# A change to a kernel

A Trainium2 kernel in raw Bass. Each change is traced through the code before it is run; then its result is given, and at the end why.

## The inputs

From the reference program:

~~~python
kernel_name = 'mk_conv_preact_d1_conv_nchw384_624409'
_drawn_inputs = setup_inputs
def setup_inputs(seed: int = 0):
    np.random.seed(seed)
    _w = jnp.asarray
    def _rec_inputs():
        import jax
        import jax.numpy as jnp
        _gk = jax.random.key(seed)
        x = -0.0001476 + 0.9999 * jax.random.normal(jax.random.fold_in(_gk, 1), (32, 384, 56, 56), jnp.float32)
        return x
    x = _rec_inputs()
    def _L0_conv_setup():
        import jax, jax.numpy as jnp
        import numpy as np
        B, C, H, W = (32, 384, 56, 56)
        key = jax.random.key(seed)
        k1, k2, k3 = jax.random.split(key, 3)
        x = jax.random.normal(k1, (B, C, H, W), dtype=jnp.float32)
        weight = jax.random.normal(k2, (C, 1, H, 1), dtype=jnp.float32) * 0.02
        bias = jax.random.normal(k3, (C,), dtype=jnp.float32)
        return {'x': x, 'weight': weight, 'bias': bias}
    _L0_conv_all = _L0_conv_setup()
    _L0_conv_in = {k: v for k, v in _L0_conv_all.items() if k in ('weight', 'bias', )}
    del _L0_conv_all
    return {
        "x": x,
        "L0_conv_weight": _L0_conv_in["weight"],
        "L0_conv_bias": _L0_conv_in["bias"],
    }
def setup_inputs(seed=0):
    import zlib
    import numpy as np
    out = dict(_drawn_inputs(seed))
    spreads = {}
    factors = {}
    for name, (base, spread) in spreads.items():
        noise = np.random.default_rng([zlib.crc32(name.encode()), seed]).standard_normal(out[name].shape)
        drawn = base * np.exp(spread * noise) if base else spread * noise
        out[name] = jnp.asarray(drawn.astype(out[name].dtype))
    for name, factor in factors.items():
        out[name] = (out[name] * factor).astype(out[name].dtype)
    return out
~~~

## The kernel

This version passes the check below.

~~~python
import itertools
from contextlib import ExitStack
import concourse.bass as bass
from concourse import mybir
ALU = mybir.AluOpType
ACT = mybir.ActivationFunctionType
AXIS = mybir.AxisListType
F32 = mybir.dt.float32
B, C, H, W = 32, 384, 56, 56
GROUPS = 32
CG = C // GROUPS
EPS = 1e-5
PAR = 2
P = 128
SIDE = P // PAR
QUARTER = SIDE // 2
LANES = ((4, 5, 6, 3), (0, 1, 2, 3))
SHARED = 3
SPARE_ROWS = ((3, QUARTER), (P - QUARTER + 3, P))
DATA = PAR * H
PIECES = ((0, P, 2, 0), (1, P, 4, 64), (35, 99, 4, 96))
WIDE = (3, P, 4)
WIDE_ROWS = 32
WIDE_SLOTS = (0, 1)
BP = 8
HALVES = 2
CH = CG // HALVES
ROW = CH * W
FREE = BP * ROW
N = BP * W
UNITS = GROUPS * B // (PAR * BP)
PER_GROUP = UNITS // GROUPS
COUNT = CG * H * W
SUBS = HALVES * BP * 2
BLOCK = SIDE * CG
TAPS = PAR * BLOCK
XS = 6
NS = 2
RS = 4
BANKS = 6
KEEP = 4
LEAD_STATS = 3
LEAD_COEF = 2
LEAD_NORM = 1
DVE_CH = (0, 2, 4, 6, 8, 10)
ACT_CH = (1, 3, 5, 7, 9, 11)
def row_of(i):
    q, g, j = i // QUARTER, i % QUARTER // 4, i % 4
    return 8 * LANES[q][j] + g
def is_data(p):
    return not (p % 4 == 3 and any(a <= p < b for a, b in SPARE_ROWS))
def through(channels, u, c):
    return u * len(channels) + sum(k <= c for k in channels)
def build(nc, x, wide, taps, bias, out):
    with ExitStack() as ctx:
        def sb(name, shape):
            return ctx.enter_context(nc.sbuf_tensor(name, shape, F32))
        def psum(name, shape):
            return ctx.enter_context(nc.psum_tensor(name, shape, F32))
        def sem(name):
            return ctx.enter_context(nc.semaphore(name))
        xt = sb("xt", [P, XS, HALVES, FREE])
        xn = sb("xn", [P, NS, HALVES, FREE])
        kept = sb("kept", [P, KEEP, N])
        runs = sb("runs", [P, 2, TAPS])
        bias_all = sb("bias_all", [P, C])
        neg_mean = sb("neg_mean", [P, P])
        avg = sb("avg", [P, P])
        avg_dev = sb("avg_dev", [P, P])
        eps = sb("eps", [P, 1])
        warm = sb("warm", [P, 1])
        three_halves = sb("three_halves", [P, BP])
        st = sb("st", [P, RS, HALVES, BP, 6])
        mpart = sb("mpart", [P, BP, 2])
        msum = sb("msum", [P, RS, BP])
        nmean = sb("nmean", [P, RS, BP])
        dev = sb("dev", [P, RS, SUBS])
        var = sb("var", [P, RS, BP])
        std = sb("std", [P, RS, BP])
        r0 = sb("r0", [P, RS, BP])
        hv = sb("hv", [P, BP])
        newt = sb("newt", [P, BP])
        rstd = sb("rstd", [P, RS, BP])
        shift = sb("shift", [P, RS, BP])
        conv = [psum(f"conv{p}", [P, 512]) for p in range(BANKS)]
        p_mean = psum("p_mean", [P, 512])
        p_var = psum("p_var", [P, 512])
        slot_zeroed = [sem(f"slot_zeroed{s}") for s in range(XS)]
        x_loaded = [[sem(f"x_loaded{s}_{h}") for h in range(HALVES)] for s in range(XS)]
        out_stored = [[sem(f"out_stored{s}_{h}") for h in range(HALVES)] for s in range(XS)]
        taps_loaded = [sem(f"taps_loaded{s}") for s in range(2)]
        bias_loaded = sem("bias_loaded")
        consts_set = sem("consts_set")
        runs_zeroed = sem("runs_zeroed")
        taps_laid = sem("taps_laid")
        pool_link = sem("pool_link")
        stats_ready = sem("stats_ready")
        msum_ready = sem("msum_ready")
        mean_ready = sem("mean_ready")
        nmean_ready = sem("nmean_ready")
        dev_ready = sem("dev_ready")
        pvar_ready = sem("pvar_ready")
        var_ready = sem("var_ready")
        std_ready = sem("std_ready")
        r0_ready = sem("r0_ready")
        coef_ready = sem("coef_ready")
        norm_ready = sem("norm_ready")
        conv_ready = sem("conv_ready")
        dve_taken = sem("dve_taken")
        act_evicted = sem("act_evicted")
        pool_added = sem("pool_added")
        def channel_of(tile, slot, c):
            half = tile[0:P, slot, c // CH, :].rearrange("k (b c w) -> k b c w", b=BP, c=CH)
            return half[:, :, c % CH, :]
        def bias_of(u, c):
            k = u // PER_GROUP * CG + c
            return bias_all[:, k:k + 1]
        def kept_of(u, c):
            return kept[:, (through(ACT_CH, u, c) - 1) % KEEP, :].rearrange("k (b w) -> k b w", b=BP)
        def bank(c):
            return conv[c % BANKS][:, 0:N]
        def bank_bw(c):
            return bank(c).rearrange("k (b w) -> k b w", b=BP)
        block = ctx.enter_context(nc.Block())
        @block.sync
        def _(sp):
            def load(n, h):
                if n >= UNITS:
                    return
                slot = n % XS
                if n >= XS:
                    sp.wait_ge(out_stored[slot][h], 16 * len(PIECES) * (n // XS))
                for a, b, step, row in PIECES[:2]:
                    sp.dma_start(xt[a:b:step, slot, h, :], x[n, row:row + len(range(a, b, step)), h, :]
                                 ).then_inc(x_loaded[slot][h], 16)
                if n in WIDE_SLOTS:
                    a, b, step = WIDE
                    sp.dma_start(xt[a:b:step, slot, h, :], wide[n, :, h, :]).then_inc(x_loaded[slot][h], 16)
                else:
                    a, b, step, row = PIECES[2]
                    sp.dma_start(xt[a:b:step, slot, h, :], x[n, row:DATA, h, :]).then_inc(x_loaded[slot][h], 16)
            def load_taps(g):
                sp.dma_start(runs[0:SIDE, g % 2, 0:BLOCK], taps[g]).then_inc(taps_loaded[g % 2], 16)
            def store(u, h):
                last = (h + 1) * CH - 1
                sp.wait_ge(dve_taken, through(DVE_CH, u, last))
                sp.wait_ge(pool_added, through(ACT_CH, u, last))
                for a, b, step, row in PIECES:
                    sp.dma_start(out[u, row:row + len(range(a, b, step)), h, :], xt[a:b:step, u % XS, h, :]
                                 ).then_inc(out_stored[u % XS][h], 16)
            for h in range(HALVES):
                load(0, h)
            for h in range(HALVES):
                load(1, h)
            sp.wait_ge(runs_zeroed, 1)
            load_taps(0)
            sp.dma_start(bias_all[:], bias).then_inc(bias_loaded, 16)
            for n in range(2, XS):
                sp.wait_ge(slot_zeroed[n], 1)
                for h in range(HALVES):
                    load(n, h)
                if n == 3:
                    load_taps(1)
            for u in range(UNITS):
                for h in range(HALVES):
                    store(u, h)
                    g = u // PER_GROUP + 2
                    if h == 1 and u % PER_GROUP == PER_GROUP - 1 and g < GROUPS:
                        load_taps(g)
                    if u >= 1:
                        load(u - 1 + XS, h)
            for s in range(XS):
                for h in range(HALVES):
                    sp.wait_ge(out_stored[s][h], 16 * len(PIECES) * len(range(s, UNITS, XS)))
        @block.gpsimd
        def _(pool):
            link = itertools.count(1)
            def chained(ins):
                ins.then_inc(pool_link, 1)
                pool.wait_ge(pool_link, next(link))
            part = 1.0 / (H * SUBS // BP)
            for m, value in ((neg_mean, -part), (avg, 1.0 / COUNT), (avg_dev, part)):
                chained(nc.gpsimd.memset(m[:], 0.0))
                for par in range(PAR):
                    side = slice(par * SIDE, (par + 1) * SIDE)
                    chained(nc.gpsimd.memset(m[side, side], value))
                for a, b in SPARE_ROWS:
                    chained(nc.gpsimd.memset(m[:, a:b:4], 0.0))
            nc.gpsimd.memset(three_halves[:], 1.5).then_inc(consts_set, 1)
            pool.wait_ge(consts_set, 2)
            nc.gpsimd.memset(xt[:, 4, :, :], 0.0).then_inc(slot_zeroed[4], 1)
            def add_means(n):
                r = n % RS
                pool.wait_ge(stats_ready, n + 1)
                chained(nc.gpsimd.tensor_tensor(
                    mpart[:], st[:, r, 0, :, :].rearrange("k b (e f) -> k b e f", e=2)[:, :, :, 1],
                    st[:, r, 1, :, :].rearrange("k b (e f) -> k b e f", e=2)[:, :, :, 1], ALU.add))
                nc.gpsimd.tensor_tensor(msum[:, r, :], mpart[:, :, 0], mpart[:, :, 1], ALU.add
                                        ).then_inc(msum_ready, 1)
            def deviations(n):
                r = n % RS
                pool.wait_ge(nmean_ready, n + 1)
                d = dev[:, r, :].rearrange("k (h b e) -> k h b e", h=HALVES, b=BP)
                for h in range(HALVES):
                    means = st[:, r, h, :, :].rearrange("k b (e f) -> k b e f", e=2)[:, :, :, 1]
                    nm = nmean[:, r, :].rearrange("k (b o) -> k b o", o=1).broadcast_to([P, BP, 2])
                    ins = nc.gpsimd.tensor_tensor(d[:, h], means, nm, ALU.add)
                    ins.then_inc(pool_link, 1)
                    top = next(link)
                pool.wait_ge(pool_link, top)
                nc.gpsimd.tensor_tensor(dev[:, r, :], dev[:, r, :], dev[:, r, :], ALU.mult).then_inc(dev_ready, 1)
            def newton(n):
                r = n % RS
                pool.wait_ge(var_ready, n + 1)
                chained(nc.gpsimd.tensor_scalar(hv[:], var[:, r, :], EPS, -0.5, ALU.add, ALU.mult))
                pool.wait_ge(r0_ready, n + 1)
                chained(nc.gpsimd.tensor_tensor(newt[:], r0[:, r, :], r0[:, r, :], ALU.mult))
                chained(nc.gpsimd.tensor_tensor(newt[:], newt[:], hv[:], ALU.mult))
                chained(nc.gpsimd.tensor_tensor(newt[:], newt[:], three_halves[:], ALU.add))
                chained(nc.gpsimd.tensor_tensor(rstd[:, r, :], newt[:], r0[:, r, :], ALU.mult))
                nc.gpsimd.tensor_tensor(shift[:, r, :], nmean[:, r, :], rstd[:, r, :], ALU.mult
                                        ).then_inc(coef_ready, 1)
            def add_x(u, c):
                pool.wait_ge(act_evicted, through(ACT_CH, u, c))
                cell = channel_of(xt, u % XS, c)
                nc.gpsimd.tensor_tensor(cell, cell, kept_of(u, c), ALU.add).then_inc(pool_added, 1)
            for n in range(LEAD_COEF):
                add_means(n)
                deviations(n)
                newton(n)
            add_means(LEAD_COEF)
            nc.gpsimd.memset(xt[:, 5, :, :], 0.0).then_inc(slot_zeroed[5], 1)
            for u in range(UNITS):
                n = u + LEAD_COEF
                add_x(u, ACT_CH[0])
                if n < UNITS:
                    deviations(n)
                for c in ACT_CH[1:4]:
                    add_x(u, c)
                if n < UNITS:
                    newton(n)
                add_x(u, ACT_CH[4])
                if n + 1 < UNITS:
                    add_means(n + 1)
                add_x(u, ACT_CH[5])
        @block.vector
        def _(dve):
            nc.vector.memset(eps[:], EPS).then_inc(consts_set, 1)
            nc.vector.memset(runs[:], 0.0).then_inc(runs_zeroed, 1)
            def stats(n, k0, k1):
                for k in range(k0, k1):
                    h, b = k // BP, k % BP
                    if b == 0:
                        dve.wait_ge(x_loaded[n % XS][h], 16 * len(PIECES) * (n // XS + 1))
                    ins = nc.vector.bn_stats(st[:, n % RS, h, b, :], xt[0:P, n % XS, h, b * ROW:(b + 1) * ROW])
                if k1 == HALVES * BP:
                    ins.then_inc(stats_ready, 1)
            def lay_out(g):
                dve.wait_ge(taps_loaded[g % 2], 16 * (g // 2 + 1))
                src = runs[0:SIDE, g % 2, 0:BLOCK].rearrange("k (t j c) -> k t j c", j=4, c=CG)
                dst = runs[SIDE:P, g % 2, BLOCK:TAPS].rearrange("k (t j c) -> k t j c", j=4, c=CG)
                nc.vector.tensor_copy(dst[:, :, 0:SHARED, :], src[:, :, 0:SHARED, :])
                nc.vector.tensor_copy(dst[:, 0:8, SHARED, :], src[:, 8:16, SHARED, :]).then_inc(taps_laid, 1)
            def add_vars(n):
                dve.wait_ge(pvar_ready, n + 1)
                parts = p_var[:, n % RS * SUBS:(n % RS + 1) * SUBS]
                nc.vector.tensor_reduce(var[:, n % RS, :], parts.rearrange("k (h b e) -> k b h e", h=HALVES, b=BP),
                                        AXIS.XY, ALU.add).then_inc(var_ready, 1)
            def invert(n):
                dve.wait_ge(std_ready, n + 1)
                nc.vector.reciprocal(r0[:, n % RS, :], std[:, n % RS, :]).then_inc(r0_ready, 1)
            def take(u, c):
                dve.wait_ge(conv_ready, u * CG + c + 1)
                cell = channel_of(xt, u % XS, c)
                nc.vector.scalar_tensor_tensor(out=cell, in0=bank_bw(c), scalar=bias_of(u, c), in1=cell,
                                               op0=ALU.add, op1=ALU.add).then_inc(dve_taken, 1)
            ALL = HALVES * BP
            stats(0, 0, ALL)
            stats(1, 0, ALL // 2)
            add_vars(0)
            stats(1, ALL // 2, ALL * 3 // 4)
            invert(0)
            stats(1, ALL * 3 // 4, ALL)
            lay_out(0)
            stats(2, 0, ALL // 2)
            add_vars(1)
            stats(2, ALL // 2, ALL * 3 // 4)
            invert(1)
            stats(2, ALL * 3 // 4, ALL)
            dve.wait_ge(bias_loaded, 16)
            ends = (3, 6, 8, 11, 13, 16)
            for u in range(UNITS):
                for k, c in enumerate(DVE_CH):
                    if u + LEAD_STATS < UNITS:
                        stats(u + LEAD_STATS, ends[k - 1] if k else 0, ends[k])
                    take(u, c)
                    if k == 1 and u % PER_GROUP == PER_GROUP - 1 and u + 1 < UNITS:
                        lay_out((u + 1) // PER_GROUP)
                    if u + LEAD_COEF < UNITS:
                        if k == 3:
                            add_vars(u + LEAD_COEF)
                        if k == 4:
                            invert(u + LEAD_COEF)
        @block.scalar
        def _(act):
            def negmean(n):
                act.wait_ge(mean_ready, n + 1)
                nc.scalar.copy(nmean[:, n % RS, :], p_mean[:, n % RS * BP:(n % RS + 1) * BP]
                               ).then_inc(nmean_ready, 1)
            def root(n):
                act.wait_ge(var_ready, n + 1)
                nc.scalar.activation(std[:, n % RS, :], var[:, n % RS, :], ACT.Sqrt, bias=eps[:, 0:1]
                                     ).then_inc(std_ready, 1)
            def normalize(n, b0, b1):
                if b0 == 0:
                    act.wait_ge(coef_ready, n + 1)
                    if n >= NS:
                        act.wait_ge(conv_ready, (n - NS + 1) * CG)
                for b in range(b0, b1):
                    part = slice(b * ROW, (b + 1) * ROW)
                    ins = nc.scalar.activation(xn[:, n % NS, :, part], xt[0:P, n % XS, :, part], ACT.Identity,
                                               scale=rstd[:, n % RS, b:b + 1], bias=shift[:, n % RS, b:b + 1])
                if b1 == BP:
                    ins.then_inc(norm_ready, 1)
            def evict(u, c):
                act.wait_ge(conv_ready, u * CG + c + 1)
                if through(ACT_CH, u, c) > KEEP:
                    act.wait_ge(pool_added, through(ACT_CH, u, c) - KEEP)
                nc.scalar.activation(kept_of(u, c), bank_bw(c), ACT.Identity, bias=bias_of(u, c)
                                     ).then_inc(act_evicted, 1)
            for n in (2, 3):
                nc.scalar.memzero(xt[:, n, :, :]).then_inc(slot_zeroed[n], 1)
            act.wait_ge(consts_set, 2)
            nc.scalar.activation(warm[:], eps[:], ACT.Sqrt)
            negmean(0)
            root(0)
            negmean(1)
            normalize(0, 0, 2)
            root(1)
            normalize(0, 2, BP)
            act.wait_ge(bias_loaded, 16)
            for u in range(UNITS):
                n, m = u + LEAD_NORM, u + LEAD_COEF
                if n < UNITS:
                    normalize(n, 0, 2)
                evict(u, ACT_CH[0])
                if m < UNITS:
                    negmean(m)
                if n < UNITS:
                    normalize(n, 2, 4)
                evict(u, ACT_CH[1])
                if n < UNITS:
                    normalize(n, 4, 5)
                evict(u, ACT_CH[2])
                if n < UNITS:
                    normalize(n, 5, 7)
                evict(u, ACT_CH[3])
                if m < UNITS:
                    root(m)
                if n < UNITS:
                    normalize(n, 7, BP)
                for c in ACT_CH[4:]:
                    evict(u, c)
        @block.tensor
        def _(pe):
            def mean(n):
                pe.wait_ge(msum_ready, n + 1)
                nc.tensor.matmul(p_mean[:, n % RS * BP:(n % RS + 1) * BP], neg_mean[:], msum[:, n % RS, :],
                                 start=True, stop=True).then_inc(mean_ready, 1)
            def variance(n):
                r = n % RS
                dst = p_var[:, r * SUBS:(r + 1) * SUBS]
                squares = st[:, r].rearrange("k h b (e f) -> k (h b e) f", e=2)[:, :, 2]
                pe.wait_ge(dev_ready, n + 1)
                nc.tensor.matmul(dst, avg[:], squares, start=True, stop=False)
                nc.tensor.matmul(dst, avg_dev[:], dev[:, r, :], start=False, stop=True).then_inc(pvar_ready, 1)
            def convolve(u, c):
                if c == 0:
                    pe.wait_ge(norm_ready, u + 1)
                    if u % PER_GROUP == 0:
                        pe.wait_ge(taps_laid, u // PER_GROUP + 1)
                before = u * CG + c - BANKS
                if before >= 0:
                    v, k = before // CG, before % CG
                    if k in DVE_CH:
                        pe.wait_ge(dve_taken, through(DVE_CH, v, k))
                    else:
                        pe.wait_ge(act_evicted, through(ACT_CH, v, k))
                lay = runs[:, u // PER_GROUP % 2, :].rearrange("k (m c) -> k m c", c=CG)
                nc.tensor.matmul(bank(c), lay[:, :, c], channel_of(xn, u % NS, c), start=True, stop=True
                                 ).then_inc(conv_ready, 1)
            pe.wait_ge(consts_set, 2)
            for n in range(LEAD_COEF):
                mean(n)
                variance(n)
            for u in range(UNITS):
                n = u + LEAD_COEF
                for c in range(CG):
                    convolve(u, c)
                    if n < UNITS:
                        if c == 2:
                            mean(n)
                        if c == 5:
                            variance(n)
def kernel(x, L0_conv_weight, L0_conv_bias):
    import numpy as np
    import concourse.bacc as bacc
    from concourse.bass_utils import run_bass_kernel_spmd
    x = np.asarray(x)
    rows = np.array([row_of(p % SIDE) for a, b, step, _ in PIECES for p in range(a, b, step)])
    sides = np.array([p // SIDE for a, b, step, _ in PIECES for p in range(a, b, step)])
    xs = x.reshape(PER_GROUP, BP, PAR, GROUPS, HALVES, CH, H, W).transpose(3, 0, 2, 6, 4, 1, 5, 7)
    xs = np.ascontiguousarray(xs).reshape(UNITS, PAR, H, HALVES, FREE)
    placed = xs[:, sides, rows]
    held = [is_data(p) for p in range(*WIDE)]
    wide = np.zeros((len(WIDE_SLOTS), WIDE_ROWS, HALVES, FREE), np.float32)
    wide[:, held] = placed[list(WIDE_SLOTS), PIECES[2][3]:]
    w = np.asarray(L0_conv_weight).reshape(GROUPS, CG, H)
    side_rows = np.array([row_of(i) for i in range(SIDE)])
    lag = (side_rows[:, None] - side_rows[None, :]) % H
    ws = np.take(w, lag, axis=2).transpose(0, 2, 3, 1)
    ws = np.where(np.array([is_data(i) for i in range(SIDE)])[:, None], ws, np.float32(0))
    ws = np.ascontiguousarray(ws).reshape(GROUPS, SIDE, BLOCK)
    bs = np.zeros((P, C), np.float32)
    bs[[is_data(p) for p in range(P)]] = np.asarray(L0_conv_bias)
    nc = bacc.Bacc("TRN2", target_bir_lowering=False, num_devices=1)
    arrays = {"x": placed, "wide": wide, "taps": ws, "bias": bs}
    aps = [nc.dram_tensor(k, a.shape, F32, kind="ExternalInput").ap() for k, a in arrays.items()]
    out = nc.dram_tensor("out", (UNITS, DATA, HALVES, FREE), F32, kind="ExternalOutput").ap()
    build(nc, *aps, out)
    got = run_bass_kernel_spmd(nc, [arrays], core_ids=[0]).results[0]["out"]
    y = np.empty((UNITS, PAR, H, HALVES, FREE), np.float32)
    y[:, sides, rows] = got
    got = y.reshape(GROUPS, PER_GROUP, PAR, H, HALVES, BP, CH, W).transpose(1, 5, 2, 0, 4, 6, 3, 7)
    return np.ascontiguousarray(got).reshape(B, C, H, W)
~~~

## The check

Each version is built for the chip and then run in the instruction-level simulator with its race detector on. The run must end, and the outputs must be finite and agree with the reference within bounds. A version can fail by a data race, a semaphore race, a deadlock, NaN or inf, wrong values, a read of memory that it has not written, or a refusal by the build. The simulator fills memory that was never written with NaN and refuses most reads of bytes that still belong to an earlier tile.

## Change 1, to the kernel above

~~~diff
--- before.py
+++ after.py
@@ -12,11 +12,12 @@
 EPS = 1e-5
 PAR = 2
 P = 128
-SIDE = P // PAR
-QUARTER = SIDE // 2
-LANES = ((4, 5, 6, 3), (0, 1, 2, 3))
-SHARED = 3
-SPARE_ROWS = ((3, QUARTER), (P - QUARTER + 3, P))
+QUARTER = 32
+GAP = None
+LANES = (((GAP, GAP, GAP, GAP), (0, 1, 2, GAP), (3, 4, 5, 6), (GAP, GAP, GAP, GAP)),
+         ((0, 1, 2, GAP), (GAP, GAP, GAP, 6), (GAP, GAP, GAP, GAP), (3, 4, 5, GAP)))
+EVEN = slice(QUARTER, 3 * QUARTER)
+LAST_ODD = (35, 64, 4)
 DATA = PAR * H
 PIECES = ((0, P, 2, 0), (1, P, 4, 64), (35, 99, 4, 96))
 WIDE = (3, P, 4)
@@ -32,8 +33,11 @@
 PER_GROUP = UNITS // GROUPS
 COUNT = CG * H * W
 SUBS = HALVES * BP * 2
-BLOCK = SIDE * CG
-TAPS = PAR * BLOCK
+TAPS = P * CG
+EVEN_ROWS = 2 * QUARTER
+EVEN_TAPS = EVEN_ROWS * CG
+ODD_ROWS = 8
+COPIES = 4
 XS = 6
 NS = 2
 RS = 4
@@ -44,14 +48,15 @@
 LEAD_NORM = 1
 DVE_CH = (0, 2, 4, 6, 8, 10)
 ACT_CH = (1, 3, 5, 7, 9, 11)
-def row_of(i):
-    q, g, j = i // QUARTER, i % QUARTER // 4, i % 4
-    return 8 * LANES[q][j] + g
-def is_data(p):
-    return not (p % 4 == 3 and any(a <= p < b for a, b in SPARE_ROWS))
+def place(p):
+    q, g, j = p // QUARTER, p % QUARTER // 4, p % 4
+    for par in range(PAR):
+        if LANES[par][q][j] is not GAP:
+            return par, 8 * LANES[par][q][j] + g
+    return None
 def through(channels, u, c):
     return u * len(channels) + sum(k <= c for k in channels)
-def build(nc, x, wide, taps, bias, out):
+def build(nc, x, wide, even_taps, odd_taps, bias, out):
     with ExitStack() as ctx:
         def sb(name, shape):
             return ctx.enter_context(nc.sbuf_tensor(name, shape, F32))
@@ -67,6 +72,10 @@
         neg_mean = sb("neg_mean", [P, P])
         avg = sb("avg", [P, P])
         avg_dev = sb("avg_dev", [P, P])
+        spots = sb("spots", [P, ODD_ROWS])
+        is_odd = sb("is_odd", [P, 1])
+        is_even = sb("is_even", [P, 1])
+        same = sb("same", [P, P])
         eps = sb("eps", [P, 1])
         warm = sb("warm", [P, 1])
         three_halves = sb("three_halves", [P, BP])
@@ -89,6 +98,7 @@
         x_loaded = [[sem(f"x_loaded{s}_{h}") for h in range(HALVES)] for s in range(XS)]
         out_stored = [[sem(f"out_stored{s}_{h}") for h in range(HALVES)] for s in range(XS)]
         taps_loaded = [sem(f"taps_loaded{s}") for s in range(2)]
+        odd_loaded = [sem(f"odd_loaded{s}") for s in range(2)]
         bias_loaded = sem("bias_loaded")
         consts_set = sem("consts_set")
         runs_zeroed = sem("runs_zeroed")
@@ -140,7 +150,10 @@
                     a, b, step, row = PIECES[2]
                     sp.dma_start(xt[a:b:step, slot, h, :], x[n, row:DATA, h, :]).then_inc(x_loaded[slot][h], 16)
             def load_taps(g):
-                sp.dma_start(runs[0:SIDE, g % 2, 0:BLOCK], taps[g]).then_inc(taps_loaded[g % 2], 16)
+                a, b, step = LAST_ODD
+                sp.dma_start(runs[EVEN, g % 2, QUARTER * CG:QUARTER * CG + EVEN_TAPS], even_taps[g]
+                             ).then_inc(taps_loaded[g % 2], 16)
+                sp.dma_start(runs[a:b:step, g % 2, :], odd_taps[g]).then_inc(odd_loaded[g % 2], 16)
             def store(u, h):
                 last = (h + 1) * CH - 1
                 sp.wait_ge(dve_taken, through(DVE_CH, u, last))
@@ -178,14 +191,28 @@
             def chained(ins):
                 ins.then_inc(pool_link, 1)
                 pool.wait_ge(pool_link, next(link))
+            first, _, step = LAST_ODD
+            chained(nc.gpsimd.memset(spots[:], 0.0))
+            chained(nc.gpsimd.affine_select(out=spots[:], in_=spots[:], compare_op=ALU.not_equal, fill=1.0,
+                                            base=-first, pattern=[[-step, ODD_ROWS]], channel_multiplier=1))
+            for n in (4, 2, 1):
+                chained(nc.gpsimd.tensor_tensor(spots[:, 0:n], spots[:, 0:n], spots[:, n:2 * n], ALU.add))
+            chained(nc.gpsimd.memset(is_odd[:], 1.0))
+            chained(nc.gpsimd.memset(is_odd[EVEN, :], 0.0))
+            chained(nc.gpsimd.tensor_tensor(is_odd[:], is_odd[:], spots[:, 0:1], ALU.add))
+            chained(nc.gpsimd.tensor_scalar(is_even[:], is_odd[:], -1.0, 1.0, ALU.mult, ALU.add))
+            chained(nc.gpsimd.memset(same[:], 0.0))
+            for par, flag in ((0, is_even), (1, is_odd)):
+                for q in range(4):
+                    held = [j for j in range(4) if LANES[par][q][j] is not GAP]
+                    if held:
+                        lo, width = held[0], len(held)
+                        cols = same[:, q * QUARTER:(q + 1) * QUARTER].rearrange("k (g j) -> k g j", j=4)
+                        wide_flag = flag[:].rearrange("k (g j) -> k g j", j=1).broadcast_to([P, 8, width])
+                        chained(nc.gpsimd.tensor_copy(cols[:, :, lo:lo + width], wide_flag))
             part = 1.0 / (H * SUBS // BP)
             for m, value in ((neg_mean, -part), (avg, 1.0 / COUNT), (avg_dev, part)):
-                chained(nc.gpsimd.memset(m[:], 0.0))
-                for par in range(PAR):
-                    side = slice(par * SIDE, (par + 1) * SIDE)
-                    chained(nc.gpsimd.memset(m[side, side], value))
-                for a, b in SPARE_ROWS:
-                    chained(nc.gpsimd.memset(m[:, a:b:4], 0.0))
+                chained(nc.gpsimd.tensor_scalar(m[:], same[:], value, None, ALU.mult))
             nc.gpsimd.memset(three_halves[:], 1.5).then_inc(consts_set, 1)
             pool.wait_ge(consts_set, 2)
             nc.gpsimd.memset(xt[:, 4, :, :], 0.0).then_inc(slot_zeroed[4], 1)
@@ -220,6 +247,14 @@
                 chained(nc.gpsimd.tensor_tensor(rstd[:, r, :], newt[:], r0[:, r, :], ALU.mult))
                 nc.gpsimd.tensor_tensor(shift[:, r, :], nmean[:, r, :], rstd[:, r, :], ALU.mult
                                         ).then_inc(coef_ready, 1)
+            def lay_out(g, q):
+                if q == 1:
+                    pool.wait_ge(taps_loaded[g % 2], 16 * (g // 2 + 1))
+                src = runs[q * QUARTER:(q + 1) * QUARTER, g % 2, :].rearrange("k (r t c) -> k r t c", r=4, c=4 * CG)
+                at = (0, 3)[q - 1] * QUARTER
+                dst = runs[at:at + QUARTER, g % 2, :].rearrange("k (r t c) -> k r t c", r=4, c=4 * CG)
+                nc.gpsimd.tensor_copy(dst[:, 0:4:3, :, 0:3 * CG], src[:, 1:3, :, 0:3 * CG]).then_inc(taps_laid, 1)
+                nc.gpsimd.tensor_copy(dst[:, 1, :, 3 * CG:4 * CG], src[:, 2, :, 3 * CG:4 * CG]).then_inc(taps_laid, 1)
             def add_x(u, c):
                 pool.wait_ge(act_evicted, through(ACT_CH, u, c))
                 cell = channel_of(xt, u % XS, c)
@@ -229,14 +264,22 @@
                 deviations(n)
                 newton(n)
             add_means(LEAD_COEF)
+            lay_out(0, 1)
+            lay_out(0, 2)
             nc.gpsimd.memset(xt[:, 5, :, :], 0.0).then_inc(slot_zeroed[5], 1)
             for u in range(UNITS):
                 n = u + LEAD_COEF
                 add_x(u, ACT_CH[0])
                 if n < UNITS:
                     deviations(n)
-                for c in ACT_CH[1:4]:
-                    add_x(u, c)
+                next_group = u % PER_GROUP == PER_GROUP - 1 and u + 1 < UNITS
+                add_x(u, ACT_CH[1])
+                if next_group:
+                    lay_out((u + 1) // PER_GROUP, 1)
+                add_x(u, ACT_CH[2])
+                if next_group:
+                    lay_out((u + 1) // PER_GROUP, 2)
+                add_x(u, ACT_CH[3])
                 if n < UNITS:
                     newton(n)
                 add_x(u, ACT_CH[4])
@@ -255,12 +298,6 @@
                     ins = nc.vector.bn_stats(st[:, n % RS, h, b, :], xt[0:P, n % XS, h, b * ROW:(b + 1) * ROW])
                 if k1 == HALVES * BP:
                     ins.then_inc(stats_ready, 1)
-            def lay_out(g):
-                dve.wait_ge(taps_loaded[g % 2], 16 * (g // 2 + 1))
-                src = runs[0:SIDE, g % 2, 0:BLOCK].rearrange("k (t j c) -> k t j c", j=4, c=CG)
-                dst = runs[SIDE:P, g % 2, BLOCK:TAPS].rearrange("k (t j c) -> k t j c", j=4, c=CG)
-                nc.vector.tensor_copy(dst[:, :, 0:SHARED, :], src[:, :, 0:SHARED, :])
-                nc.vector.tensor_copy(dst[:, 0:8, SHARED, :], src[:, 8:16, SHARED, :]).then_inc(taps_laid, 1)
             def add_vars(n):
                 dve.wait_ge(pvar_ready, n + 1)
                 parts = p_var[:, n % RS * SUBS:(n % RS + 1) * SUBS]
@@ -281,7 +318,6 @@
             stats(1, ALL // 2, ALL * 3 // 4)
             invert(0)
             stats(1, ALL * 3 // 4, ALL)
-            lay_out(0)
             stats(2, 0, ALL // 2)
             add_vars(1)
             stats(2, ALL // 2, ALL * 3 // 4)
@@ -294,8 +330,6 @@
                     if u + LEAD_STATS < UNITS:
                         stats(u + LEAD_STATS, ends[k - 1] if k else 0, ends[k])
                     take(u, c)
-                    if k == 1 and u % PER_GROUP == PER_GROUP - 1 and u + 1 < UNITS:
-                        lay_out((u + 1) // PER_GROUP)
                     if u + LEAD_COEF < UNITS:
                         if k == 3:
                             add_vars(u + LEAD_COEF)
@@ -378,7 +412,9 @@
                 if c == 0:
                     pe.wait_ge(norm_ready, u + 1)
                     if u % PER_GROUP == 0:
-                        pe.wait_ge(taps_laid, u // PER_GROUP + 1)
+                        g = u // PER_GROUP
+                        pe.wait_ge(taps_laid, COPIES * (g + 1))
+                        pe.wait_ge(odd_loaded[g % 2], 16 * (g // 2 + 1))
                 before = u * CG + c - BANKS
                 if before >= 0:
                     v, k = before // CG, before % CG
@@ -407,24 +443,30 @@
     import concourse.bacc as bacc
     from concourse.bass_utils import run_bass_kernel_spmd
     x = np.asarray(x)
-    rows = np.array([row_of(p % SIDE) for a, b, step, _ in PIECES for p in range(a, b, step)])
-    sides = np.array([p // SIDE for a, b, step, _ in PIECES for p in range(a, b, step)])
+    places = [place(p) for p in range(P)]
+    held = [p for a, b, step, _ in PIECES for p in range(a, b, step)]
+    sides = np.array([places[p][0] for p in held])
+    rows = np.array([places[p][1] for p in held])
     xs = x.reshape(PER_GROUP, BP, PAR, GROUPS, HALVES, CH, H, W).transpose(3, 0, 2, 6, 4, 1, 5, 7)
     xs = np.ascontiguousarray(xs).reshape(UNITS, PAR, H, HALVES, FREE)
     placed = xs[:, sides, rows]
-    held = [is_data(p) for p in range(*WIDE)]
+    full = [places[p] is not None for p in range(*WIDE)]
     wide = np.zeros((len(WIDE_SLOTS), WIDE_ROWS, HALVES, FREE), np.float32)
-    wide[:, held] = placed[list(WIDE_SLOTS), PIECES[2][3]:]
+    wide[:, full] = placed[list(WIDE_SLOTS), PIECES[2][3]:]
     w = np.asarray(L0_conv_weight).reshape(GROUPS, CG, H)
-    side_rows = np.array([row_of(i) for i in range(SIDE)])
-    lag = (side_rows[:, None] - side_rows[None, :]) % H
-    ws = np.take(w, lag, axis=2).transpose(0, 2, 3, 1)
-    ws = np.where(np.array([is_data(i) for i in range(SIDE)])[:, None], ws, np.float32(0))
-    ws = np.ascontiguousarray(ws).reshape(GROUPS, SIDE, BLOCK)
+    ws = np.zeros((GROUPS, P, P, CG), np.float32)
+    for par in range(PAR):
+        at = np.array([p for p in range(P) if places[p] and places[p][0] == par])
+        row = np.array([places[p][1] for p in at])
+        lag = (row[:, None] - row[None, :]) % H
+        ws[:, at[:, None], at[None, :]] = np.take(w, lag, axis=2).transpose(0, 2, 3, 1)
+    evens = np.where(np.array([pl is not None and pl[0] == 0 for pl in places])[None, :, None, None], ws, 0)
+    evens = np.ascontiguousarray(evens[:, EVEN, EVEN]).reshape(GROUPS, EVEN_ROWS, EVEN_TAPS)
+    odds = np.ascontiguousarray(ws[:, slice(*LAST_ODD)]).reshape(GROUPS, ODD_ROWS, TAPS)
     bs = np.zeros((P, C), np.float32)
-    bs[[is_data(p) for p in range(P)]] = np.asarray(L0_conv_bias)
+    bs[held] = np.asarray(L0_conv_bias)
     nc = bacc.Bacc("TRN2", target_bir_lowering=False, num_devices=1)
-    arrays = {"x": placed, "wide": wide, "taps": ws, "bias": bs}
+    arrays = {"x": placed, "wide": wide, "even_taps": evens, "odd_taps": odds, "bias": bs}
     aps = [nc.dram_tensor(k, a.shape, F32, kind="ExternalInput").ap() for k, a in arrays.items()]
     out = nc.dram_tensor("out", (UNITS, DATA, HALVES, FREE), F32, kind="ExternalOutput").ap()
     build(nc, *aps, out)
~~~

### Trace

1. The diff in order.
   - Constants: `LANES` becomes a per-parity, per-quarter table; `EVEN` is partitions 32..95 and `LAST_ODD` is (35, 64, 4).
   - Sizes: `TAPS` = 128*12 = 1536, `EVEN_TAPS` = 64*12 = 768, `COPIES` = 4.
   - `place` replaces `row_of` and `is_data`.
   - New SBUF: `spots`, `is_odd`, `is_even`, `same`. New semaphores: `odd_loaded[0..1]`.
   - `load_taps` issues two DMAs into `runs`.
   - Pool builds the averaging matrices from flags.
   - `lay_out` moves from VectorE to Pool as four copies per group, between the `add_x` calls.
   - PE waits on `taps_laid` at 4*(g+1) and on `odd_loaded`.
   - The host builds `even_taps` and `odd_taps`, and `bs` uses `held`.

2. Placement. Parity 0 holds row blocks 0,1,2 at j=0..2 of quarter 1, and 3..6 in quarter 2. Parity 1 holds 0,1,2 in quarter 0, 6 at j=3 of quarter 1, and 3,4,5 in quarter 3. That gives 24+32+32+24 = 112 data partitions; the spares are 3,7,..,31 and 99,..,127. `PIECES` covers 64 even partitions, then 1,5,..,125 (32), then 35,39,..,95 (16), total 112. The row offsets 0, 64 and 96 still fit.

3. Averaging matrices. `affine_select` evaluates p - 35 - 4k, so `spots` is 1 at p = 35+4k for k = 0..7. The adds for n = 4, 2, 1 fold the eight columns into column 0; each is waited through `chained`. `is_odd` starts at 1, goes to 0 on 32..95, then gains 1 at 35,..,63. `is_even` is 1 - `is_odd`. The columns of `same` take the flag of their parity; for odd quarter 1, `held` = [3], lo = 3, width 1. Spare columns stay zero from the memset. Are the spare rows, which keep flag 1, harmful? The spare x bytes come from `wide` zeros or slot memsets, so their means and squares are 0. `neg_mean` has zero spare columns, so `nmean` there is 0 and `dev` is 0. The values are right.

4. Operand legality of the additions. All the new Pool work is on SBUF, none on PSUM. `is_odd[EVEN, :]` starts at partition 32 and spans 64; the Trainium skill does not give a span limit for that start, so nothing printed settles a refusal. Each later quarter copy starts at 0, 32, 64 or 96 and spans 32. `dst[:, 0:4:3]` picks r = 0 and 3, matching the two indices of `src[:, 1:3]`. The new tensors add 32+4+4+512 bytes per partition before padding, while `runs` keeps its size: 2*1536 floats before and after.

5. Tap values. For group g, the even DMA puts columns m = 32..95 on partitions 32..95 at elements 384..1151; `evens` zeroes the rows of 35,39,..,63. The odd DMA fills elements 0..1535 of those eight partitions. `lay_out(g, 1)` copies source r = 1 (even blocks 0,1,2) and r = 2 (3,4,5), j = 0..2, to r = 0 and r = 3 of partitions 0..31. Its second copy takes r = 2, j = 3 (block 6) to r = 1, j = 3. These are exactly the odd parity's column places. `lay_out(g, 2)` does the same from 64..95 to 96..127. The rest of `runs` is zero from the VectorE memset, which SP waits for through `runs_zeroed`. Copies onto spare partitions multiply xn = 0 while finite, so settled contents give correct values.

6. Semaphore counts. Each group makes two `lay_out` calls of two increments: 4 after group 0, 8 after group 1, 128 after group 31. PE waits 4*(g+1), the whole total at that point. `odd_loaded[g%2]` gets 16 per load, and PE waits 16*(g//2+1): 16 for g = 0 and 1, 32 for g = 2, 256 for g = 31. Only one load per slot is in flight, because the next load follows the store of the previous group's last unit.

7. Could Pool deadlock? UNITS = 32*32/16 = 64, so PER_GROUP is 2. For u = 1, `lay_out(1, 1)` waits `taps_loaded[1]` >= 16, which SP issued after n = 3. It sits after `add_x(1, 3)`, and PE needs it only at u = 2. For u = 3, group 2's load is issued after the store of u = 1, which needs Pool only through unit 1. In the prologue, `load_taps(0)` needs only `runs_zeroed`. No cycle appears.

8. Slot reuse: group 2's DMAs overwrite slot 0. The last `dve_taken` and `pool_added` of u = 1 imply that PE finished those convolutions, and PE had waited on all `taps_laid` and `odd_loaded` of group 0. That closes reuse across groups.

9. Within one load, do the two DMAs touch common bytes? The first destination is `runs[EVEN, g % 2, 384:1152]`, which includes partitions 35,39,..,63. The second is `runs[35:64:4, g % 2, :]`, which includes elements 384..1151 of the same partitions. So 8 partitions * 3072 bytes are written twice, with zeros first and real odd taps second. No `sp.wait_ge(taps_loaded...)` stands between them. The Trainium skill's "DMA: Bandwidth & Descriptors" says that DMAs on one queue or engine are not ordered in completion, only the waited semaphore orders them. PE waits for both to finish, which does not decide which write landed last. If the zeros land last, odd block 6 loses taps in columns 32..95, of which only the j = 3 places of quarter 1 hold nonzero taps.

10. Does Pool's read meet the odd write? `lay_out(0, 1)` waits only `pool.wait_ge(taps_loaded[g % 2], ...)`, then reads partitions 32..63, r = 1 and 2, j = 0..2. That includes partition 35, elements 384.. and 768.., which the odd DMA writes. The `odd_loaded` wait belongs to PE alone. Does an earlier Pool wait carry it? `add_means(2)` waits `stats_ready` 3, hence `x_loaded[2]`; those loads were issued later on SP, on 16 engines against the odd DMA's 8, and by the same page each engine's increment lands only after that engine's earlier writes, so for g = 0 their completion covers the odd DMA. For g = 1 the waits up to `add_x(1, 3)` reach PE's wait on `odd_loaded[0]` only. For g = 1 the read is unordered too, though its bytes go to spare partitions.

11. Weighing. Layout, counts and slot reuse hold. Two unordered overlaps exist: DMA write against DMA write on partitions 35..63 from the first `load_taps`, and, from group 1 on, Pool read against the odd DMA write. The first occurs in every group and the second in every group from group 1 on, whatever the timing, and the detector should meet one before any value is compared. The remaining doubt is a detector that treats one queue's DMAs as completing in order, and the partition span in step 4. The forecast is a data race.

Verdict before the run: it fails with a data race (chance of passing: 12 in 100).

### Result

The version was refused by the build.

~~~text
AssertionError: Memset output 0 (is_odd) accesses 64 partitions starting at partition 32; an SBUF/PSUM operand of a non-DMA instruction must start at partition 0 (up to 128 partitions), 64 (up to 64) or 32 or 96 (up to 32)
  line 472, in kernel: build(nc, *aps, out)
  line 188, in build: @block.gpsimd
  line 201, in _: chained(nc.gpsimd.memset(is_odd[EVEN, :], 0.0))
~~~

## Trying a fix

The message refuses the Memset whose output `is_odd` spans 64 partitions from partition 32: a non-DMA operand starting there may span at most 32. The change's `EVEN = slice(QUARTER, 3 * QUARTER)` is 32..95, and `is_odd[EVEN, :]` uses it on Pool; step 4 left this open. The other printed use of `EVEN` on chip is a DMA, which the rule exempts, and the `lay_out` copies span 32. Two chained memsets, from 32 and from 64, supply the same zeros. The build stopped before the faults of steps 9 and 10 could show, so both are mended too. SP waits for the even taps before it issues the odd ones, since one queue orders no two writes; Pool waits for `odd_loaded` before it copies from those partitions.

~~~diff
--- before.py
+++ after.py
@@ -154,4 +154,5 @@
                 sp.dma_start(runs[EVEN, g % 2, QUARTER * CG:QUARTER * CG + EVEN_TAPS], even_taps[g]
                              ).then_inc(taps_loaded[g % 2], 16)
+                sp.wait_ge(taps_loaded[g % 2], 16 * (g // 2 + 1))
                 sp.dma_start(runs[a:b:step, g % 2, :], odd_taps[g]).then_inc(odd_loaded[g % 2], 16)
             def store(u, h):
@@ -199,5 +200,6 @@
                 chained(nc.gpsimd.tensor_tensor(spots[:, 0:n], spots[:, 0:n], spots[:, n:2 * n], ALU.add))
             chained(nc.gpsimd.memset(is_odd[:], 1.0))
-            chained(nc.gpsimd.memset(is_odd[EVEN, :], 0.0))
+            for q in (1, 2):
+                chained(nc.gpsimd.memset(is_odd[q * QUARTER:(q + 1) * QUARTER, :], 0.0))
             chained(nc.gpsimd.tensor_tensor(is_odd[:], is_odd[:], spots[:, 0:1], ALU.add))
             chained(nc.gpsimd.tensor_scalar(is_even[:], is_odd[:], -1.0, 1.0, ALU.mult, ALU.add))
@@ -251,4 +253,5 @@
                 if q == 1:
                     pool.wait_ge(taps_loaded[g % 2], 16 * (g // 2 + 1))
+                    pool.wait_ge(odd_loaded[g % 2], 16 * (g // 2 + 1))
                 src = runs[q * QUARTER:(q + 1) * QUARTER, g % 2, :].rearrange("k (r t c) -> k r t c", r=4, c=4 * CG)
                 at = (0, 3)[q - 1] * QUARTER
~~~

Both memsets keep to 32 partitions, and `chained` counts the extra one itself. The SP wait depends only on a DMA already issued, and each odd load precedes Pool's wait without needing it, so no cycle arises. The waited totals match one load per slot and group; the next load follows `pool_added` of the group's last unit. What remains is a build refusal of another new Pool operation, such as the `None` scalar or the stepped copy. Chance of passing: 82 in 100.

The patched version failed with a data race.

~~~text
RaceCondition: Serialization hazard (Pool instruction with Q7 core 2 reading SBUF partitions 32-47 then Pool instruction with Q7 core 0 reading SBUF partitions 32-47): the earlier instruction is Pool instruction #50 and engine Pool is only synchronized with Pool instructions through #49 when the current instruction issues; two Q7 cores both reading, or both writing, the same 16 SBUF partitions at the same time can corrupt data and hang the Pool engine (seen on trn2 hardware). Make the Pool engine wait for the earlier instruction's completion before it issues the current one.
Earlier instruction:
I-1398 :  PL TensorTensor wait:S[pool_link]>=36 out=[dt.float32@msum_set+16:[[32, 128], [1, 8]]] in=[dt.float32@mpart_set:[[16, 128], [2, 8]], dt.float32@mpart_set+1:[[16, 128], [2, 8]]] op=AluOpType.add  update:S[msum_ready]++1
Current instruction:
[cut]
~~~

### A second try, on top of the first

The partition refusal is gone, and a fault that it hid now shows. Pool #50, the 128-partition add of `add_means` that raises `msum_ready`, uses core 2 on partitions 32-47, while Pool is synchronized only through #49. The current instruction is cut; it is likely the first copy of `lay_out(0, 1)`, whose source starts at partition 32, so core 0 reads 32-47. The change set this off by moving `lay_out` to Pool between full-height instructions. The clash repeats before each quarter copy in the loop, after `add_x`, and in reverse after each pair. A wait on `msum_ready` or `pool_added` before, and on `taps_laid` after, closes both sides. The two copies of one call share start partitions. All other Pool instructions off partition 0 are the setup memsets, already chained.

~~~diff
--- before.py
+++ after.py
@@ -259,4 +259,5 @@
                 nc.gpsimd.tensor_copy(dst[:, 0:4:3, :, 0:3 * CG], src[:, 1:3, :, 0:3 * CG]).then_inc(taps_laid, 1)
                 nc.gpsimd.tensor_copy(dst[:, 1, :, 3 * CG:4 * CG], src[:, 2, :, 3 * CG:4 * CG]).then_inc(taps_laid, 1)
+                pool.wait_ge(taps_laid, COPIES * g + 2 * q)
             def add_x(u, c):
                 pool.wait_ge(act_evicted, through(ACT_CH, u, c))
@@ -268,4 +269,5 @@
                 newton(n)
             add_means(LEAD_COEF)
+            pool.wait_ge(msum_ready, LEAD_COEF + 1)
             lay_out(0, 1)
             lay_out(0, 2)
@@ -279,7 +281,9 @@
                 add_x(u, ACT_CH[1])
                 if next_group:
+                    pool.wait_ge(pool_added, through(ACT_CH, u, ACT_CH[1]))
                     lay_out((u + 1) // PER_GROUP, 1)
                 add_x(u, ACT_CH[2])
                 if next_group:
+                    pool.wait_ge(pool_added, through(ACT_CH, u, ACT_CH[2]))
                     lay_out((u + 1) // PER_GROUP, 2)
                 add_x(u, ACT_CH[3])
~~~

Each new wait counts only Pool increments already issued, so no cycle is added: `msum_ready` reaches 3 after `add_means(2)`, `pool_added` counts the `add_x` just issued, and `taps_laid` reaches 4g+2 and then 4g+4. Completion of the last full-height instruction implies that every core is past the earlier ones. The build now accepts the new operations. What remains is a value error in the tap placement or a race later in the program, both judged unlikely. Chance of passing: 87 in 100.

The patched version passed the check.

The run confirms both cures for the check; nothing was run on a chip. The guess that the left-out instruction is the first copy of `lay_out(0, 1)` stays unproven. No run tested the `load_taps` and `odd_loaded` waits alone. The patch gives up the overlap of the two tap loads, and of Pool's cores around the copies. The `taps_laid` wait between the prologue's two `lay_out` calls is more order than needed.

## Why change 1 failed

Two rules decide the case, and both come from messages. The first limits the span of a non-DMA operand by its start partition. The passing kernel kept to it: `m[side, side]` starts at 0 or 64 with 64 partitions.

The second concerns the Q7 cores, which are counted from the operand's start partition. Pool instructions with different start partitions and no completion wait between them can put two cores on the same 16 partitions, and program order does not separate them. Two reads are enough, so it matters even where no data passes between the instructions. Before the change the layout copies ran on VectorE, and the Pool memsets on `m[side, side]` were chained on both sides.

On a chip. The build refuses this version, so no program exists and nothing reaches a chip.

The trace in hindsight. Step 4 reached the first fault and let it go with "nothing printed settles a refusal". A 64-partition compute operand from 32 was a new form: the passing kernel had none. Step 11 ranked races first, although a refusal by the build comes before any race check.

No step saw the second fault. Step 4 tested the quarter copies for legal start and span, and steps 7 to 10 followed deadlock, reuse and data. None asked which core serves a partition in the instruction before.

Steps 9 and 10 hold: the two loads name common bytes with no wait between them, and from group 1 on Pool reads some of them with nothing that orders the read after the odd load. No run showed either race, because the patch ordered both before the race detector first ran. In the patched version the odd load starts after the even one has landed, and Pool waits for both.

To carry over. When a change gives a compute instruction a new partition slice, check its start and span as a pair before looking for races: by the message, a non-DMA operand that starts at 32 or 96 may span up to 32 partitions, while the same slice in a plain `dma_start`, as in `load_taps`, is exempt from that rule. On Pool, also compare its start with those of all Pool instructions, not only the adjacent ones, from which no completion wait separates it, and wait for completion where two cores would meet on the same partitions.
